# A change to a kernel

A Trainium2 kernel in raw Bass. Each change is traced through the code before it is run; then its result is given, and at the end why.

## The inputs

From the reference program:

~~~python
kernel_name = 'mk_conv_seq_d2_conv_nchw512_r2_399a17'
~~~

The reference program's inputs, by name, type and shape:

~~~text
x: float32 [16, 256, 32, 32]
L0_conv_theta_w: float32 [32, 256]
L0_conv_phi_w: float32 [32, 256]
L0_conv_g_w: float32 [128, 256]
L0_conv_o_w: float32 [256, 128]
L0_conv_gamma: float32 []
L1_conv_inhibition_filter: float32 [27]
~~~

## The kernel

This version passes the check below.

~~~python
from contextlib import ExitStack
import concourse.bass as bass
from concourse import mybir
ALU = mybir.AluOpType
ACT = mybir.ActivationFunctionType
AXIS = mybir.AxisListType
F32 = mybir.dt.float32
F32R = mybir.dt.float32r
P = 128
def attention_then_channel_filter(nc, x, theta_wT, phi_wT, g_wT, o_w, gamma, taps, out, ring):
    B, C, HW = x.shape
    K = theta_wT.shape[1]
    CG = g_wT.shape[1]
    SIDE = 32
    M = HW // 4
    TAPS = taps.shape[1]
    CT = C // P
    MT = M // P
    HALF = HW // 2
    NT = HALF // P
    RH = HALF // SIDE
    MH = M // 2
    R_SHIFT = 3 * K
    SHIFT_ROWS = 2 * 2 * NT
    K_AUG = R_SHIFT + SHIFT_ROWS
    REACH = TAPS // 2
    K_EDGE = 3 * 2 * REACH
    assert HW == SIDE * SIDE and C == 2 * P and CG == P and K == 32 and HALF == 512
    PAIRS = B // 2
    x_v = x.rearrange("b (t p) n -> b p t n", p=P)
    out_v = out.rearrange("b (t p) n -> b p t n", p=P)
    with ExitStack() as ctx:
        def sb(name, shape, dt=F32):
            return ctx.enter_context(nc.sbuf_tensor(name, shape, dt))
        def sem(name):
            return ctx.enter_context(nc.semaphore(name))
        tp_raw = sb("tp_raw", [P, CT, 2, K])
        g_raw = sb("g_raw", [P, CT, P])
        w_hi = sb("w_hi", [P, 2, CT, P], F32R)
        w_lo = sb("w_lo", [P, 2, CT, P], F32R)
        o_sb = sb("o_sb", [P, CT, CG])
        gamma_sb = sb("gamma_sb", [P, 1])
        taps_sb = sb("taps_sb", [1, TAPS])
        ring_sb = sb("ring_sb", [1, 2 * C])
        band_rev = sb("band_rev", [P, CT, C])
        band = sb("band", [P, CT, C])
        band_hi = sb("band_hi", [P, CT, C], F32R)
        band_lo = sb("band_lo", [P, CT, C], F32R)
        edge_w = sb("edge_w", [K_EDGE, CT * P], F32R)
        w2 = sb("w2", [P, C])
        w2_hi = sb("w2_hi", [P, C], F32R)
        w2_lo = sb("w2_lo", [P, C], F32R)
        ident = sb("ident", [P, P])
        own_tile = sb("own_tile", [SHIFT_ROWS, 2 * NT, P])
        ident_r = sb("ident_r", [P, P], F32R)
        x_raw = sb("x_raw", [P, 2, CT, HW])
        x_hi = sb("x_hi", [P, 2, CT, HW], F32R)
        x_lo = sb("x_lo", [P, 2, CT, HW], F32R)
        x_edge = sb("x_edge", [K_EDGE, 2, CT, HW], F32R)
        theta_aug = sb("theta_aug", [P, 2, HW], F32R)
        phi_aug = sb("phi_aug", [P, 2, M], F32R)
        phi_pool = sb("phi_pool", [2 * K, M])
        g_pool = sb("g_pool", [P, M])
        gT_hi = sb("gT_hi", [P, MT, CG], F32R)
        gT_lo = sb("gT_lo", [P, MT, CG], F32R)
        neg_max = sb("neg_max", [P, 2 * NT])
        exp_sum = sb("exp_sum", [P, 2 * NT])
        ln_sum = sb("ln_sum", [P, 2 * NT])
        shift = sb("shift", [P, 2 * NT])
        shift_parts = sb("shift_parts", [P, 2 * NT, 2], F32R)
        prob = sb("prob", [P, 2, MT, HALF])
        prob_hi = sb("prob_hi", [P, 2, MT, HALF], F32R)
        prob_lo = sb("prob_lo", [P, 2, MT, HALF], F32R)
        att_hi = sb("att_hi", [P, 2, HALF], F32R)
        att_lo = sb("att_lo", [P, 2, HALF], F32R)
        y = sb("y", [P, 2, CT, HW])
        psX = ctx.enter_context(nc.psum_tensor("psX", [P, 2, HALF], F32))
        psZ = ctx.enter_context(nc.psum_tensor("psZ", [P, 2, HALF], F32))
        psY = ctx.enter_context(nc.psum_tensor("psY", [P, 2, HALF], F32))
        psV = ctx.enter_context(nc.psum_tensor("psV", [P, 2, HALF], F32))
        scores_ps = [psX, psZ]
        thetaphi_ps = [psY[:, 0, :], psY[:, 1, :]]
        g_ps = [psV[:, 0, :], psY[:, 1, :]]
        att_ps = [psV[:, 1, :], psY[:, 0, :]]
        gT_ps = psY[:, 1, 0:MT * CG]
        out_ps = [[psV[:, 0, :], psV[:, 1, :]], [psY[:, 0, :], psY[:, 1, :]]]
        w2_ps = psV[:, 1, 0:C]
        shift_ps = psX[0:SHIFT_ROWS, 0, 0:P]
        proj_w_loaded = sem("proj_w_loaded")
        o_loaded = sem("o_loaded")
        taps_loaded = sem("taps_loaded")
        ring_zeroed = sem("ring_zeroed")
        ring_filled = sem("ring_filled")
        ring_ready = sem("ring_ready")
        ring_stored = sem("ring_stored")
        band_loaded = sem("band_loaded")
        band_ready = sem("band_ready")
        proj_w_hi_ready = sem("proj_w_hi_ready")
        proj_w_ready = sem("proj_w_ready")
        band_parts_ready = sem("band_parts_ready")
        edge_w_loaded = sem("edge_w_loaded")
        w2_done = sem("w2_done")
        w2_scaled = sem("w2_scaled")
        w2_parts_ready = sem("w2_parts_ready")
        ident_zeroed = sem("ident_zeroed")
        ident_ready = sem("ident_ready")
        ident_r_ready = sem("ident_r_ready")
        own_tile_ready = sem("own_tile_ready")
        phi_ones_ready = sem("phi_ones_ready")
        x0_loaded = [sem("x0_loaded0"), sem("x0_loaded1")]
        x_loaded = [sem("x_loaded0"), sem("x_loaded1")]
        x_hi_ready = [sem("x_hi_ready0"), sem("x_hi_ready1")]
        x_lo_ready = sem("x_lo_ready")
        x_edge_loaded = [sem("x_edge_loaded0"), sem("x_edge_loaded1")]
        thetaphi_done = sem("thetaphi_done")
        theta_hi_ready = sem("theta_hi_ready")
        theta_lo_ready = sem("theta_lo_ready")
        phi_pooled = sem("phi_pooled")
        phi_hi_ready = sem("phi_hi_ready")
        phi_ready = sem("phi_ready")
        g_done = sem("g_done")
        g_pooled = sem("g_pooled")
        gT_done = sem("gT_done")
        gT_hi_ready = sem("gT_hi_ready")
        gT_lo_ready = sem("gT_lo_ready")
        scores_done = sem("scores_done")
        neg_max_ready = sem("neg_max_ready")
        exp_sum_ready = sem("exp_sum_ready")
        ln_sum_ready = sem("ln_sum_ready")
        shift_ready = sem("shift_ready")
        shift_hi_ready = sem("shift_hi_ready")
        shift_parts_ready = sem("shift_parts_ready")
        shift_rows_done = sem("shift_rows_done")
        shift_rows_ready = sem("shift_rows_ready")
        scoresT_done = sem("scoresT_done")
        prob_ready = sem("prob_ready")
        prob_hi_ready = sem("prob_hi_ready")
        prob_lo_ready = sem("prob_lo_ready")
        att_done = sem("att_done")
        att_hi_ready = sem("att_hi_ready")
        att_lo_ready = sem("att_lo_ready")
        x_used = sem("x_used")
        out_done = sem("out_done")
        out_evacuated = sem("out_evacuated")
        y_stored = [sem("y_stored0"), sem("y_stored1")]
        block = ctx.enter_context(nc.Block())
        def upto(per_image, i, par, within):
            return i * (2 * per_image) + (par * per_image + within)
        def following(i, par):
            return (i, 1) if par == 0 else (i + 1, 0)
        def over_images(engine, image):
            image(0, 0)
            image(0, 1)
            with engine.Fori(1, PAIRS - 1) as i:
                image(i, 0)
                image(i, 1)
            image(PAIRS - 1, 0)
            image(PAIRS - 1, 1)
        def is_number(i):
            return isinstance(i, int)
        def has_next(i, par):
            return not (is_number(i) and i == PAIRS - 1 and par == 1)
        def has_next_but_one(i, par):
            return not (is_number(i) and i == PAIRS - 1)
        def is_first(i, par):
            return is_number(i) and i == 0 and par == 0
        @block.sync
        def _(sp):
            def load(i, par):
                sp.dma_start(x_raw[:, par], x_v[2 * i + par]).then_inc(x_loaded[par], 16)
            sp.dma_start(tp_raw[:, :, 0, :], theta_wT.rearrange("(t p) k -> p t k", p=P)).then_inc(proj_w_loaded, 16)
            sp.dma_start(tp_raw[:, :, 1, :], phi_wT.rearrange("(t p) k -> p t k", p=P)).then_inc(proj_w_loaded, 16)
            for h in range(2):
                cols = slice(h * HALF, (h + 1) * HALF)
                sp.dma_start(x_raw[:, 0, :, cols], x_v[0][:, :, cols]).then_inc(x0_loaded[h], 16)
            sp.dma_start(g_raw[:], g_wT.rearrange("(t p) k -> p t k", p=P)).then_inc(proj_w_loaded, 16)
            sp.wait_ge(ring_ready, 1)
            sp.dma_start(ring, ring_sb[0:1, :]).then_inc(ring_stored, 16)
            sp.wait_ge(ring_stored, 16)
            for t in range(CT):
                diagonals = bass.AP(tensor=ring.tensor, offset=t * P, ap=[[1, P], [1, C]])
                sp.dma_start(band_rev[:, t, :], diagonals).then_inc(band_loaded, 16)
            load(0, 1)
            def stack_edges(dst, loaded, parts):
                for n, part in enumerate(parts):
                    for e, rows in enumerate((slice(0, REACH), slice(P - REACH, P))):
                        row = (2 * n + e) * REACH
                        sp.dma_start(dst[row:row + REACH].bitcast(F32), part[rows].bitcast(F32)).then_inc(loaded, 16)
            def x_edges(i, par):
                sp.wait_ge(x_lo_ready, upto(2, i, par, 2))
                stack_edges(x_edge[:, par], x_edge_loaded[par], (x_hi[:, par], x_lo[:, par], x_hi[:, par]))
            sp.wait_ge(band_parts_ready, 2)
            hi, lo = (b[:, :, :].rearrange("p t c -> p (t c)")[:, P:P + CT * P] for b in (band_hi, band_lo))
            stack_edges(edge_w[:, :], edge_w_loaded, (hi, hi, lo))
            x_edges(0, 0)
            def image(i, par):
                if has_next(i, par):
                    x_edges(*following(i, par))
                if has_next_but_one(i, par):
                    sp.wait_ge(x_lo_ready, upto(2, i, par, 2))
                    load(i + 1, par)
                sp.wait_ge(out_evacuated, upto(4, i, par, 4))
                sp.dma_start(out_v[2 * i + par], y[:, par]).then_inc(y_stored[par], 16)
            over_images(sp, image)
            sp.wait_ge(y_stored[0], 16 * PAIRS)
            sp.wait_ge(y_stored[1], 16 * PAIRS)
        @block.gpsimd
        def _(pool):
            pool.dma_start(o_sb[:], o_w.rearrange("(t p) k -> p t k", p=P)).then_inc(o_loaded, 16)
            pool.dma_start(gamma_sb[:], gamma.partition_broadcast(P)).then_inc(o_loaded, 16)
            nc.gpsimd.memset(ident[:], 0.0).then_inc(ident_zeroed, 1)
            pool.wait_ge(ident_zeroed, 1)
            nc.gpsimd.affine_select(out=ident[:], in_=ident[:], compare_op=ALU.not_equal, fill=1.0, base=0,
                                    pattern=[[-1, P]], channel_multiplier=1).then_inc(ident_ready, 1)
            nc.gpsimd.memset(own_tile[:], 1.0).then_inc(own_tile_ready, 1)
            pool.wait_ge(own_tile_ready, 1)
            nc.gpsimd.affine_select(out=own_tile[:], in_=own_tile[:], compare_op=ALU.is_ge, fill=0.0, base=0,
                                    pattern=[[-2, 2 * NT], [0, P]], channel_multiplier=1).then_inc(own_tile_ready, 1)
            pool.wait_ge(own_tile_ready, 2)
            nc.gpsimd.affine_select(out=own_tile[:], in_=own_tile[:], compare_op=ALU.is_ge, fill=0.0, base=1,
                                    pattern=[[2, 2 * NT], [0, P]], channel_multiplier=-1).then_inc(own_tile_ready, 1)
            def x_low(i, par, h):
                cols = slice(h * HALF, (h + 1) * HALF)
                pool.wait_ge(x_hi_ready[h], upto(1, i, par, 1))
                nc.gpsimd.tensor_tensor(x_lo[:, par, :, cols], x_raw[:, par, :, cols],
                                        x_hi[:, par, :, cols].bitcast(F32), ALU.subtract).then_inc(x_lo_ready, 1)
            for h in range(2):
                x_low(0, 1, h)
            def image(i, par):
                if has_next_but_one(i, par):
                    for h in range(2):
                        x_low(i + 1, par, h)
            over_images(pool, image)
        @block.scalar
        def _(act):
            nc.scalar.preload_act_table_set("natural_log_exp_and_others")
            nc.scalar.preload_act_table_set("natural_log_exp_and_others")
            act.dma_start(taps_sb[:], taps).then_inc(taps_loaded, 16)
            def x_high(i, par, h):
                cols = slice(h * HALF, (h + 1) * HALF)
                act.wait_ge(x_loaded[par], 16 * (i + par))
                if not is_number(i) or i > 0:
                    act.wait_ge(x_used, upto(2, i, par, h - 3))
                nc.scalar.copy(x_hi[:, par, :, cols], x_raw[:, par, :, cols]).then_inc(x_hi_ready[h], 1)
            def theta_high(i, par, h):
                act.wait_ge(thetaphi_done, upto(2, i, par, h + 1))
                nc.scalar.copy(theta_aug[0:2 * K, par, h * HALF:(h + 1) * HALF],
                               thetaphi_ps[h][0:2 * K, :]).then_inc(theta_hi_ready, 1)
            def exp_sums(i, par, h):
                act.wait_ge(neg_max_ready, upto(2, i, par, h + 1))
                tiles = scores_ps[h][:, :, :].rearrange("p a (b m) -> p (a b) m", m=M)
                for t in range(NT):
                    col = h * NT + t
                    last = nc.scalar.activation(tiles[:, t, :], tiles[:, t, :], ACT.Exp,
                                                bias=neg_max[:, col:col + 1], accum_out=exp_sum[:, col:col + 1])
                last.then_inc(exp_sum_ready, 1)
            def ln_sums(i, par):
                act.wait_ge(exp_sum_ready, upto(2, i, par, 2))
                nc.scalar.activation(ln_sum[:], exp_sum[:], ACT.Ln).then_inc(ln_sum_ready, 1)
            def probabilities(i, par, h):
                act.wait_ge(scoresT_done, upto(2, i, par, h + 1))
                nc.scalar.activation(prob[:, h], scores_ps[h][:, :, :], ACT.Exp).then_inc(prob_ready, 1)
            def probabilities_high(i, par, h):
                nc.scalar.activation(prob_hi[:, h], scores_ps[h][:, :, :], ACT.Exp).then_inc(prob_hi_ready, 1)
            def att_high(i, par, h):
                act.wait_ge(att_done, upto(2, i, par, h + 1))
                nc.scalar.copy(att_hi[:, h, :], att_ps[h]).then_inc(att_hi_ready, 1)
            def out_of_psum(i, par, h, f):
                act.wait_ge(out_done, upto(4, i, par, 2 * h + f + 1))
                nc.scalar.copy(y[:, par, f, h * HALF:(h + 1) * HALF], out_ps[h][f]).then_inc(out_evacuated, 1)
            for h in range(2):
                act.wait_ge(x0_loaded[h], 16)
                cols = slice(h * HALF, (h + 1) * HALF)
                nc.scalar.copy(x_hi[:, 0, :, cols], x_raw[:, 0, :, cols]).then_inc(x_hi_ready[h], 1)
            for h in range(2):
                theta_high(0, 0, h)
            for h in range(2):
                x_high(0, 1, h)
            for h in range(2):
                exp_sums(0, 0, h)
            ln_sums(0, 0)
            def image(i, par):
                ni, npar = following(i, par)
                ahead = has_next(i, par)
                probabilities(i, par, 0)
                if ahead:
                    theta_high(ni, npar, 0)
                probabilities_high(i, par, 0)
                probabilities(i, par, 1)
                if ahead:
                    theta_high(ni, npar, 1)
                probabilities_high(i, par, 1)
                att_high(i, par, 0)
                if ahead:
                    exp_sums(ni, npar, 0)
                att_high(i, par, 1)
                if ahead:
                    exp_sums(ni, npar, 1)
                    ln_sums(ni, npar)
                if not (is_number(i) and i == 0):
                    act.wait_ge(y_stored[par], 16 * i)
                for f in range(CT):
                    out_of_psum(i, par, 0, f)
                if has_next_but_one(i, par):
                    x_high(i + 1, par, 1)
                for f in range(CT):
                    out_of_psum(i, par, 1, f)
            over_images(act, image)
        @block.vector
        def _(dve):
            nc.vector.memset(ring_sb[:], 0.0).then_inc(ring_zeroed, 1)
            nc.vector.memset(phi_aug[R_SHIFT:P, :, :].bitcast(F32), 1.0).then_inc(phi_ones_ready, 1)
            dve.wait_ge(taps_loaded, 16)
            dve.wait_ge(ring_zeroed, 1)
            mid = C - 1 - REACH
            nc.vector.tensor_copy(ring_sb[0:1, 0:REACH], taps_sb[0:1, TAPS - REACH:]).then_inc(ring_filled, 1)
            nc.vector.tensor_copy(ring_sb[0:1, mid + C:2 * C - 1], taps_sb[0:1, 0:REACH]).then_inc(ring_filled, 1)
            nc.vector.tensor_copy(ring_sb[0:1, mid:mid + TAPS], taps_sb[0:1, :]).then_inc(ring_filled, 1)
            dve.wait_ge(ring_filled, 3)
            nc.vector.tensor_scalar_add(ring_sb[0:1, C - 1:C], ring_sb[0:1, C - 1:C], 1.0).then_inc(ring_ready, 1)
            dve.wait_ge(proj_w_loaded, 3 * 16)
            twice = tp_raw[:, :, :, :].rearrange("p t a (r k) -> p (t a) r k", r=1).broadcast_to([P, 2 * CT, 2, K])
            tp_hi, tp_lo = (w[:, 0].rearrange("p t (a r k) -> p (t a) r k", a=2, r=2) for w in (w_hi, w_lo))
            nc.vector.tensor_copy(tp_hi, twice).then_inc(proj_w_hi_ready, 1)
            nc.vector.tensor_copy(w_hi[:, 1], g_raw[:]).then_inc(proj_w_hi_ready, 1)
            dve.wait_ge(proj_w_hi_ready, 2)
            nc.vector.tensor_tensor(tp_lo, twice, tp_hi.bitcast(F32), ALU.subtract).then_inc(proj_w_ready, 1)
            nc.vector.tensor_tensor(w_lo[:, 1], g_raw[:], w_hi[:, 1].bitcast(F32), ALU.subtract).then_inc(proj_w_ready, 1)
            def band_parts():
                dve.wait_ge(band_loaded, CT * 16)
                nc.vector.tensor_copy(band[:], band_rev[:, :, ::-1]).then_inc(band_ready, 1)
                dve.wait_ge(band_ready, 1)
                nc.vector.tensor_copy(band_hi[:], band[:]).then_inc(band_parts_ready, 1)
                dve.wait_ge(band_parts_ready, 1)
                nc.vector.tensor_tensor(band_lo[:], band[:], band_hi[:].bitcast(F32),
                                        ALU.subtract).then_inc(band_parts_ready, 1)
            def w2_parts():
                dve.wait_ge(w2_done, 1)
                dve.wait_ge(o_loaded, 2 * 16)
                nc.vector.tensor_scalar(w2[:], w2_ps, gamma_sb[:, 0:1], None, ALU.mult).then_inc(w2_scaled, 1)
                dve.wait_ge(w2_scaled, 1)
                nc.vector.tensor_copy(w2_hi[:], w2[:]).then_inc(w2_parts_ready, 1)
                dve.wait_ge(w2_parts_ready, 1)
                nc.vector.tensor_tensor(w2_lo[:], w2[:], w2_hi[:].bitcast(F32), ALU.subtract).then_inc(w2_parts_ready, 1)
            def x_high(i, par, h):
                cols = slice(h * HALF, (h + 1) * HALF)
                dve.wait_ge(x_loaded[par], 16 * (i + par))
                if not is_number(i) or i > 0:
                    dve.wait_ge(x_used, upto(2, i, par, h - 3))
                nc.vector.tensor_copy(x_hi[:, par, :, cols], x_raw[:, par, :, cols]).then_inc(x_hi_ready[h], 1)
            def pool2(dst, src):
                nonlocal_view = src.rearrange("p (r a c b) -> p r c a b", a=2, b=2, c=SIDE // 2)
                return nc.vector.tensor_reduce(dst.rearrange("p (r c) -> p r c", c=SIDE // 2), nonlocal_view,
                                               AXIS.XY, ALU.max)
            def theta_low(i, par, h):
                cols = slice(h * HALF, (h + 1) * HALF)
                dve.wait_ge(theta_hi_ready, upto(2, i, par, h + 1))
                nc.vector.tensor_tensor(theta_aug[2 * K:3 * K, par, cols], thetaphi_ps[h][0:K, :],
                                        theta_aug[0:K, par, cols].bitcast(F32), ALU.subtract).then_inc(theta_lo_ready, 1)
            def pool_phi(i, par, h):
                dve.wait_ge(thetaphi_done, upto(2, i, par, h + 1))
                pool2(phi_pool[:, h * MH:(h + 1) * MH], thetaphi_ps[h][2 * K:4 * K, :]).then_inc(phi_pooled, 1)
            def split_phi(i, par):
                dve.wait_ge(phi_pooled, upto(2, i, par, 2))
                nc.vector.tensor_copy(phi_aug[2 * K:3 * K, par, :], phi_pool[0:K, :])
                nc.vector.tensor_copy(phi_aug[0:2 * K, par, :], phi_pool[:, :]).then_inc(phi_hi_ready, 1)
                dve.wait_ge(phi_hi_ready, upto(1, i, par, 1))
                nc.vector.tensor_tensor(phi_aug[K:2 * K, par, :], phi_pool[K:2 * K, :],
                                        phi_aug[K:2 * K, par, :].bitcast(F32), ALU.subtract).then_inc(phi_ready, 1)
            def pool_g(i, par, h):
                dve.wait_ge(g_done, upto(2, i, par, h + 1))
                pool2(g_pool[:, h * MH:(h + 1) * MH], g_ps[h]).then_inc(g_pooled, 1)
            def split_gT(i, par):
                dve.wait_ge(gT_done, upto(1, i, par, 1))
                nc.vector.tensor_copy(gT_hi[:, :, :], gT_ps.rearrange("p (t c) -> p t c", t=MT)).then_inc(gT_hi_ready, 1)
                dve.wait_ge(gT_hi_ready, upto(1, i, par, 1))
                nc.vector.tensor_tensor(gT_lo[:, :, :], gT_ps.rearrange("p (t c) -> p t c", t=MT),
                                        gT_hi[:, :, :].bitcast(F32), ALU.subtract).then_inc(gT_lo_ready, 1)
            def maxima(i, par, h):
                dve.wait_ge(scores_done, upto(2, i, par, h + 1))
                tiles = scores_ps[h][:, :, :].rearrange("p a (b m) -> p (a b) m", m=M)
                nc.vector.tensor_reduce(neg_max[:, h * NT:(h + 1) * NT], tiles, AXIS.X, ALU.max,
                                        negate=True).then_inc(neg_max_ready, 1)
            def shifts(i, par):
                dve.wait_ge(ln_sum_ready, upto(1, i, par, 1))
                nc.vector.tensor_tensor(shift[:], neg_max[:], ln_sum[:], ALU.subtract).then_inc(shift_ready, 1)
                dve.wait_ge(shift_ready, upto(1, i, par, 1))
                nc.vector.tensor_copy(shift_parts[:, :, 0], shift[:]).then_inc(shift_hi_ready, 1)
                dve.wait_ge(shift_hi_ready, upto(1, i, par, 1))
                nc.vector.tensor_tensor(shift_parts[:, :, 1], shift[:], shift_parts[:, :, 0].bitcast(F32),
                                        ALU.subtract).then_inc(shift_parts_ready, 1)
            def shift_rows(i, par):
                dve.wait_ge(shift_rows_done, upto(1, i, par, 1))
                row = shift_ps[:, :].rearrange("q (o n) -> q o n", o=1).broadcast_to([SHIFT_ROWS, NT, P])
                rows = theta_aug[R_SHIFT:K_AUG, par, :].rearrange("q (t n) -> q t n", n=P)
                for h in range(2):
                    tiles = slice(h * NT, (h + 1) * NT)
                    nc.vector.tensor_tensor(rows[:, tiles, :], row, own_tile[:, tiles, :],
                                            ALU.mult).then_inc(shift_rows_ready, 1)
            def prob_low(i, par, h):
                dve.wait_ge(prob_ready, upto(2, i, par, h + 1))
                dve.wait_ge(prob_hi_ready, upto(2, i, par, h + 1))
                nc.vector.tensor_tensor(prob_lo[:, h], prob[:, h], prob_hi[:, h].bitcast(F32),
                                        ALU.subtract).then_inc(prob_lo_ready, 1)
            def att_low(i, par, h):
                dve.wait_ge(att_hi_ready, upto(2, i, par, h + 1))
                nc.vector.tensor_tensor(att_lo[:, h, :], att_ps[h], att_hi[:, h, :].bitcast(F32),
                                        ALU.subtract).then_inc(att_lo_ready, 1)
            for h in range(2):
                cols = slice(h * HALF, (h + 1) * HALF)
                dve.wait_ge(x_hi_ready[h], 1)
                nc.vector.tensor_tensor(x_lo[:, 0, :, cols], x_raw[:, 0, :, cols], x_hi[:, 0, :, cols].bitcast(F32),
                                        ALU.subtract).then_inc(x_lo_ready, 1)
            for h in range(2):
                pool_phi(0, 0, h)
                theta_low(0, 0, h)
            split_phi(0, 0)
            dve.wait_ge(ident_ready, 1)
            nc.vector.tensor_copy(ident_r[:], ident[:]).then_inc(ident_r_ready, 1)
            maxima(0, 0, 0)
            maxima(0, 0, 1)
            band_parts()
            for h in range(2):
                pool_g(0, 0, h)
            split_gT(0, 0)
            w2_parts()
            shifts(0, 0)
            dve.wait_ge(own_tile_ready, 3)
            shift_rows(0, 0)
            def image(i, par):
                ni, npar = following(i, par)
                ahead = has_next(i, par)
                if ahead:
                    pool_phi(ni, npar, 0)
                    theta_low(ni, npar, 0)
                prob_low(i, par, 0)
                if ahead:
                    pool_phi(ni, npar, 1)
                    theta_low(ni, npar, 1)
                    split_phi(ni, npar)
                prob_low(i, par, 1)
                if ahead:
                    pool_g(ni, npar, 0)
                    maxima(ni, npar, 0)
                att_low(i, par, 0)
                if ahead:
                    maxima(ni, npar, 1)
                    pool_g(ni, npar, 1)
                att_low(i, par, 1)
                if has_next_but_one(i, par):
                    x_high(i + 1, par, 0)
                if ahead:
                    split_gT(ni, npar)
                    shifts(ni, npar)
                    shift_rows(ni, npar)
            over_images(dve, image)
        @block.tensor
        def _(pe):
            def three(dst, w_parts, v_parts, first, last):
                (wh, wl), (vh, vl) = w_parts, v_parts
                nc.tensor.matmul(dst, wh, vh, start=first, stop=False)
                nc.tensor.matmul(dst, wh, vl, start=False, stop=False)
                return nc.tensor.matmul(dst, wl, vh, start=False, stop=last)
            def x_parts(par, t, h):
                cols = slice(h * HALF, (h + 1) * HALF)
                return x_hi[:, par, t, cols], x_lo[:, par, t, cols]
            def project(kind, dst, i, par, h, done):
                pe.wait_ge(x_lo_ready, upto(2, i, par, h + 1))
                for t in range(CT):
                    last = three(dst, (w_hi[:, kind, t, :], w_lo[:, kind, t, :]), x_parts(par, t, h),
                                 t == 0, t == CT - 1)
                last.then_inc(done, 1)
            def theta_phi(i, par, h):
                if not is_number(i) or i > 0:
                    pe.wait_ge(out_evacuated, upto(4, i, par, h - 5))
                project(0, thetaphi_ps[h], i, par, h, thetaphi_done)
            def g_projection(i, par, h):
                if h == 0 and (not is_number(i) or i > 0):
                    pe.wait_ge(out_evacuated, upto(4, i, par, -7))
                if h == 1:
                    pe.wait_ge(theta_lo_ready, upto(2, i, par, 2))
                    pe.wait_ge(phi_pooled, upto(2, i, par, 2))
                project(1, g_ps[h], i, par, h, g_done)
            def transpose_g(i, par):
                pe.wait_ge(g_pooled, upto(2, i, par, 2))
                for t in range(MT):
                    last = nc.tensor.transpose(gT_ps[:, t * CG:(t + 1) * CG], g_pool[:, t * P:(t + 1) * P], ident[:])
                last.then_inc(gT_done, 1)
            def scores(i, par, h):
                pe.wait_ge(theta_lo_ready, upto(2, i, par, h + 1))
                pe.wait_ge(phi_ready, upto(1, i, par, 1))
                if not is_first(i, par):
                    pe.wait_ge(prob_hi_ready, upto(2, i, par, h - 1))
                tiles = scores_ps[h][:, :, :].rearrange("p a (b m) -> p (a b) m", m=M)
                for t in range(NT):
                    n0 = h * HALF + t * P
                    last = nc.tensor.matmul(tiles[:, t, :], theta_aug[0:R_SHIFT, par, n0:n0 + P],
                                            phi_aug[0:R_SHIFT, par, :], start=True, stop=True)
                last.then_inc(scores_done, 1)
            def shifts_to_rows(i, par):
                pe.wait_ge(shift_parts_ready, upto(1, i, par, 1))
                nc.tensor.matmul(shift_ps, shift_parts[:, :, :].rearrange("p t s -> p (t s)"), ident_r[:],
                                 start=True, stop=True).then_inc(shift_rows_done, 1)
            def scores_transposed(i, par, h):
                pe.wait_ge(shift_rows_ready, upto(2, i, par, 2 if h == 0 else 2))
                for t in range(MT):
                    last = nc.tensor.matmul(scores_ps[h][:, t, :], phi_aug[0:K_AUG, par, t * P:(t + 1) * P],
                                            theta_aug[0:K_AUG, par, h * HALF:(h + 1) * HALF], start=True, stop=True)
                last.then_inc(scoresT_done, 1)
            def attend(i, par, h):
                if h == 0:
                    pe.wait_ge(gT_lo_ready, upto(1, i, par, 1))
                    if not is_first(i, par):
                        pe.wait_ge(out_evacuated, upto(4, i, par, -2))
                    else:
                        pe.wait_ge(w2_scaled, 1)
                else:
                    if has_next(i, par):
                        ni, npar = following(i, par)
                        pe.wait_ge(theta_lo_ready, upto(2, ni, npar, 1))
                        pe.wait_ge(phi_pooled, upto(2, ni, npar, 1))
                    else:
                        pe.wait_ge(out_evacuated, upto(4, i, par, -1))
                pe.wait_ge(prob_lo_ready, upto(2, i, par, h + 1))
                for t in range(MT):
                    last = three(att_ps[h], (gT_hi[:, t, :], gT_lo[:, t, :]), (prob_hi[:, h, t, :], prob_lo[:, h, t, :]),
                                 t == 0, t == MT - 1)
                last.then_inc(att_done, 1)
            def filter_x(i, par, h, f):
                if is_first(i, par) and h == 0 and f == 0:
                    pe.wait_ge(band_parts_ready, 2)
                    pe.wait_ge(edge_w_loaded, 6 * 16)
                cols = slice(f * P, (f + 1) * P)
                three(out_ps[h][f], (band_hi[:, f, cols], band_lo[:, f, cols]), x_parts(par, f, h), True, False)
                if h == 0 and f == 0:
                    pe.wait_ge(x_edge_loaded[par], 6 * 16 * (i + 1))
                other = 1 - f
                last = nc.tensor.matmul(out_ps[h][f], edge_w[:, other * P:(other + 1) * P],
                                        x_edge[:, par, other, h * HALF:(h + 1) * HALF], start=False, stop=False)
                if f == CT - 1:
                    last.then_inc(x_used, 1)
            def add_attention(i, par, h, f):
                if is_first(i, par) and h == 0 and f == 0:
                    pe.wait_ge(w2_parts_ready, 2)
                pe.wait_ge(att_lo_ready, upto(2, i, par, h + 1))
                cols = slice(f * P, (f + 1) * P)
                three(out_ps[h][f], (w2_hi[:, cols], w2_lo[:, cols]), (att_hi[:, h, :], att_lo[:, h, :]),
                      False, True).then_inc(out_done, 1)
            pe.wait_ge(proj_w_ready, 2)
            for h in range(2):
                theta_phi(0, 0, h)
            g_projection(0, 0, 0)
            pe.wait_ge(phi_ones_ready, 1)
            for h in range(2):
                scores(0, 0, h)
            g_projection(0, 0, 1)
            pe.wait_ge(ident_ready, 1)
            transpose_g(0, 0)
            pe.wait_ge(o_loaded, 2 * 16)
            pe.wait_ge(band_ready, 1)
            for t in range(CT):
                last = nc.tensor.matmul(w2_ps, o_sb[:, t, :], band[:, t, :], start=t == 0, stop=t == CT - 1)
            last.then_inc(w2_done, 1)
            pe.wait_ge(ident_r_ready, 1)
            shifts_to_rows(0, 0)
            def image(i, par):
                ni, npar = following(i, par)
                ahead = has_next(i, par)
                scores_transposed(i, par, 0)
                if ahead:
                    theta_phi(ni, npar, 0)
                scores_transposed(i, par, 1)
                if ahead:
                    theta_phi(ni, npar, 1)
                    g_projection(ni, npar, 0)
                attend(i, par, 0)
                if ahead:
                    g_projection(ni, npar, 1)
                    scores(ni, npar, 0)
                attend(i, par, 1)
                if ahead:
                    scores(ni, npar, 1)
                if ahead:
                    pe.wait_ge(g_pooled, upto(2, ni, npar, 1))
                filter_x(i, par, 0, 0)
                pe.wait_ge(att_lo_ready, upto(2, i, par, 1))
                filter_x(i, par, 0, 1)
                for f in range(CT):
                    add_attention(i, par, 0, f)
                if ahead:
                    transpose_g(ni, npar)
                pe.wait_ge(att_lo_ready, upto(2, i, par, 2))
                filter_x(i, par, 1, 0)
                if ahead:
                    pe.wait_ge(gT_lo_ready, upto(1, ni, npar, 1))
                filter_x(i, par, 1, 1)
                if ahead:
                    shifts_to_rows(ni, npar)
                for f in range(CT):
                    add_attention(i, par, 1, f)
            over_images(pe, image)
def kernel(x, L0_conv_theta_w, L0_conv_phi_w, L0_conv_g_w, L0_conv_o_w, L0_conv_gamma, L1_conv_inhibition_filter):
    import numpy as np
    import concourse.bacc as bacc
    from concourse.bass_utils import run_bass_kernel_spmd
    x = np.asarray(x)
    B, C, H, W = x.shape
    arrays = {
        "x": np.ascontiguousarray(x).reshape(B, C, H * W),
        "theta_wT": np.ascontiguousarray(np.asarray(L0_conv_theta_w).T),
        "phi_wT": np.ascontiguousarray(np.asarray(L0_conv_phi_w).T),
        "g_wT": np.ascontiguousarray(np.asarray(L0_conv_g_w).T),
        "o_w": np.ascontiguousarray(np.asarray(L0_conv_o_w)),
        "gamma": np.asarray(L0_conv_gamma).reshape(1),
        "taps": np.asarray(L1_conv_inhibition_filter).reshape(1, -1),
    }
    nc = bacc.Bacc("TRN2", target_bir_lowering=False, num_devices=1)
    aps = [nc.dram_tensor(name, a.shape, mybir.dt.from_np(a.dtype), kind="ExternalInput").ap()
           for name, a in arrays.items()]
    out = nc.dram_tensor("out", (B, C, H * W), F32, kind="ExternalOutput").ap()
    ring = nc.dram_tensor("ring", (1, 2 * C), F32, kind="Internal").ap()
    attention_then_channel_filter(nc, *aps, out, ring)
    got = run_bass_kernel_spmd(nc, [arrays], core_ids=[0])
    return got.results[0]["out"].reshape(B, C, H, W)
~~~

## The check

Each version is built for the chip and then run in the instruction-level simulator with its race detector on. The run must end, and the outputs must be finite and agree with the reference within bounds. A version can fail by a data race, a semaphore race, a deadlock, NaN or inf, wrong values, a read of memory that it has not written, or a refusal by the build. The simulator fills memory that was never written with NaN and refuses most reads of bytes that still belong to an earlier tile.

## Change 1, to the kernel above

~~~diff
--- before.py
+++ after.py
@@ -85,8 +85,11 @@
         gT_ps = psY[:, 1, 0:MT * CG]
         out_ps = [[psV[:, 0, :], psV[:, 1, :]], [psY[:, 0, :], psY[:, 1, :]]]
         w2_ps = psV[:, 1, 0:C]
-        shift_ps = psX[0:SHIFT_ROWS, 0, 0:P]
+        shift_ps = psZ[0:SHIFT_ROWS, 0, 0:P]
         proj_w_loaded = sem("proj_w_loaded")
+        g_w_loaded = sem("g_w_loaded")
+        g_w_hi_ready = sem("g_w_hi_ready")
+        g_w_ready = sem("g_w_ready")
         o_loaded = sem("o_loaded")
         taps_loaded = sem("taps_loaded")
         ring_zeroed = sem("ring_zeroed")
@@ -173,7 +176,7 @@
             for h in range(2):
                 cols = slice(h * HALF, (h + 1) * HALF)
                 sp.dma_start(x_raw[:, 0, :, cols], x_v[0][:, :, cols]).then_inc(x0_loaded[h], 16)
-            sp.dma_start(g_raw[:], g_wT.rearrange("(t p) k -> p t k", p=P)).then_inc(proj_w_loaded, 16)
+            sp.dma_start(g_raw[:], g_wT.rearrange("(t p) k -> p t k", p=P)).then_inc(g_w_loaded, 16)
             sp.wait_ge(ring_ready, 1)
             sp.dma_start(ring, ring_sb[0:1, :]).then_inc(ring_stored, 16)
             sp.wait_ge(ring_stored, 16)
@@ -318,14 +321,12 @@
             nc.vector.tensor_copy(ring_sb[0:1, mid:mid + TAPS], taps_sb[0:1, :]).then_inc(ring_filled, 1)
             dve.wait_ge(ring_filled, 3)
             nc.vector.tensor_scalar_add(ring_sb[0:1, C - 1:C], ring_sb[0:1, C - 1:C], 1.0).then_inc(ring_ready, 1)
-            dve.wait_ge(proj_w_loaded, 3 * 16)
+            dve.wait_ge(proj_w_loaded, 2 * 16)
             twice = tp_raw[:, :, :, :].rearrange("p t a (r k) -> p (t a) r k", r=1).broadcast_to([P, 2 * CT, 2, K])
             tp_hi, tp_lo = (w[:, 0].rearrange("p t (a r k) -> p (t a) r k", a=2, r=2) for w in (w_hi, w_lo))
             nc.vector.tensor_copy(tp_hi, twice).then_inc(proj_w_hi_ready, 1)
-            nc.vector.tensor_copy(w_hi[:, 1], g_raw[:]).then_inc(proj_w_hi_ready, 1)
-            dve.wait_ge(proj_w_hi_ready, 2)
+            dve.wait_ge(proj_w_hi_ready, 1)
             nc.vector.tensor_tensor(tp_lo, twice, tp_hi.bitcast(F32), ALU.subtract).then_inc(proj_w_ready, 1)
-            nc.vector.tensor_tensor(w_lo[:, 1], g_raw[:], w_hi[:, 1].bitcast(F32), ALU.subtract).then_inc(proj_w_ready, 1)
             def band_parts():
                 dve.wait_ge(band_loaded, CT * 16)
                 nc.vector.tensor_copy(band[:], band_rev[:, :, ::-1]).then_inc(band_ready, 1)
@@ -411,6 +412,10 @@
                 dve.wait_ge(x_hi_ready[h], 1)
                 nc.vector.tensor_tensor(x_lo[:, 0, :, cols], x_raw[:, 0, :, cols], x_hi[:, 0, :, cols].bitcast(F32),
                                         ALU.subtract).then_inc(x_lo_ready, 1)
+            dve.wait_ge(g_w_loaded, 16)
+            nc.vector.tensor_copy(w_hi[:, 1], g_raw[:]).then_inc(g_w_hi_ready, 1)
+            dve.wait_ge(g_w_hi_ready, 1)
+            nc.vector.tensor_tensor(w_lo[:, 1], g_raw[:], w_hi[:, 1].bitcast(F32), ALU.subtract).then_inc(g_w_ready, 1)
             for h in range(2):
                 pool_phi(0, 0, h)
                 theta_low(0, 0, h)
@@ -473,6 +478,8 @@
             def theta_phi(i, par, h):
                 if not is_number(i) or i > 0:
                     pe.wait_ge(out_evacuated, upto(4, i, par, h - 5))
+                elif par == 1:
+                    pe.wait_ge(*((theta_lo_ready, 1) if h == 0 else (gT_lo_ready, 1)))
                 project(0, thetaphi_ps[h], i, par, h, thetaphi_done)
             def g_projection(i, par, h):
                 if h == 0 and (not is_number(i) or i > 0):
@@ -502,7 +509,7 @@
                 nc.tensor.matmul(shift_ps, shift_parts[:, :, :].rearrange("p t s -> p (t s)"), ident_r[:],
                                  start=True, stop=True).then_inc(shift_rows_done, 1)
             def scores_transposed(i, par, h):
-                pe.wait_ge(shift_rows_ready, upto(2, i, par, 2 if h == 0 else 2))
+                pe.wait_ge(shift_rows_ready, upto(2, i, par, h + 1))
                 for t in range(MT):
                     last = nc.tensor.matmul(scores_ps[h][:, t, :], phi_aug[0:K_AUG, par, t * P:(t + 1) * P],
                                             theta_aug[0:K_AUG, par, h * HALF:(h + 1) * HALF], start=True, stop=True)
@@ -546,14 +553,16 @@
                 cols = slice(f * P, (f + 1) * P)
                 three(out_ps[h][f], (w2_hi[:, cols], w2_lo[:, cols]), (att_hi[:, h, :], att_lo[:, h, :]),
                       False, True).then_inc(out_done, 1)
-            pe.wait_ge(proj_w_ready, 2)
+            pe.wait_ge(proj_w_ready, 1)
             for h in range(2):
                 theta_phi(0, 0, h)
+            pe.wait_ge(g_w_ready, 1)
             g_projection(0, 0, 0)
             pe.wait_ge(phi_ones_ready, 1)
             for h in range(2):
                 scores(0, 0, h)
             g_projection(0, 0, 1)
+            theta_phi(0, 1, 0)
             pe.wait_ge(ident_ready, 1)
             transpose_g(0, 0)
             pe.wait_ge(o_loaded, 2 * 16)
@@ -561,17 +570,20 @@
             for t in range(CT):
                 last = nc.tensor.matmul(w2_ps, o_sb[:, t, :], band[:, t, :], start=t == 0, stop=t == CT - 1)
             last.then_inc(w2_done, 1)
+            pe.wait_ge(g_pooled, 1)
+            g_projection(0, 1, 0)
             pe.wait_ge(ident_r_ready, 1)
             shifts_to_rows(0, 0)
             def image(i, par):
                 ni, npar = following(i, par)
                 ahead = has_next(i, par)
                 scores_transposed(i, par, 0)
-                if ahead:
+                if ahead and not is_first(i, par):
                     theta_phi(ni, npar, 0)
                 scores_transposed(i, par, 1)
                 if ahead:
                     theta_phi(ni, npar, 1)
+                if ahead and not is_first(i, par):
                     g_projection(ni, npar, 0)
                 attend(i, par, 0)
                 if ahead:
~~~

### Trace

**Step 1, the hunks.**
- `shift_ps` moves from psX bank 0 to psZ bank 0, still partitions 0 to 15, 128 columns.
- Three new semaphores: `g_w_loaded`, `g_w_hi_ready`, `g_w_ready`.
- The `g_raw` load on SP increments `g_w_loaded` in place of `proj_w_loaded`.
- On DVE, `proj_w_loaded` is awaited at 32 and `proj_w_hi_ready` at 1; the two g-weight instructions leave this spot.
- They return after the `x_lo` halves of image (0,0), before `pool_phi(0, 0, 0)`.
- `theta_phi` gets a wait for (0,1): `theta_lo_ready` 1 for h=0, `gT_lo_ready` 1 for h=1.
- `scores_transposed` waits for `shift_rows_ready` at `h + 1`, where both halves had used 2.
- In the PE prologue, `proj_w_ready` is awaited at 1 and `g_w_ready` at 1; `theta_phi(0, 1, 0)` and `g_projection(0, 1, 0)` are issued early.
- In `image(0, 0)` those two calls are skipped.

**Step 2, weight counts.** `proj_w_loaded` now receives two DMAs, 32 in all, and the wait is 32. That is the full sum, so no partial completion can meet it. `g_w_loaded` has one DMA and a wait of 16. `tp_hi` increments `proj_w_hi_ready` to 1, DVE waits 1, and `tp_lo` makes `proj_w_ready` 1, which PE awaits. No line still asks for 2 or 48.

**Step 3, are the g weights ready before their first read?** The first reader is `g_projection(0, 0, 0)` with `w_hi[:, 1]` and `w_lo[:, 1]`. `pe.wait_ge(g_w_ready, 1)` stands immediately before it. The increment is on the `w_lo[:, 1]` subtract, which itself follows `dve.wait_ge(g_w_hi_ready, 1)`. While DVE writes kind 1, PE may be reading kind 0 of the same tensors. The byte ranges `[:, 0]` and `[:, 1]` are disjoint. Later projections come after this wait on the same queue.

**Step 4, does the moved DVE pair close a cycle?** DVE waits for `x_hi_ready[h]` at 1, which ACT gives after `x0_loaded`, and then for `g_w_loaded`. SP issues the `g_raw` load before its wait on `ring_ready`. PE needs `proj_w_ready` and `x_lo_ready`, both incremented before the g pair. Nothing in this chain waits on PE.

**Step 5, early `theta_phi(0, 1, 0)`: operands.** It waits for `x_lo_ready` at 0+2+1 = 3. The first two increments are DVE's. The third is Pool's `x_low(0, 1, 0)`, which waits for `x_hi_ready[0]` at 2. Could Pool's increment arrive before DVE's second? ACT issues `x_high(0, 1, 0)` only after `theta_high(0, 0, 1)`, which waits for `thetaphi_done` 2, and that needs `x_lo_ready` 2. The order is therefore forced. `x_high(0, 1, 0)` also needs `x_loaded[1]` at 16. SP issues `load(0, 1)` after the ring and diagonal DMAs, which depend only on DVE's first instructions. No dependence on later PE work exists, so PE is released.

**Step 6, early `theta_phi(0, 1, 0)`: psY bank 0.** Its earlier readers are `theta_high(0,0,0)`, `pool_phi(0,0,0)` and `theta_low(0,0,0)`. `theta_low` waits for `theta_hi_ready` 1, covering ACT. PE has also passed `phi_ready` 1 in `scores(0, 0, h)`, and DVE reached that only after `phi_pooled` 2. All three readers are finished. DVE may read psY bank 1 in `pool_g(0, 0, 1)` meanwhile, a different bank. The next writer of bank 0 is `attend(0, 0, 1)`, which waits for `theta_lo_ready` 3 and `phi_pooled` 3. Those cover the readers of the new result.

**Step 7, `theta_phi(0, 1, 1)`: psY bank 1.** That bank held `g_ps[1]`, then `gT_ps`. `transpose_g(0, 0)` waits for `g_pooled` 2. `split_gT` reads gT twice, its second read incrementing `gT_lo_ready` to 1, after the wait on `gT_hi_ready`. The new wait covers both reads. `split_gT(0, 0)` precedes `w2_parts` on DVE and needs only `gT_done`, so it is reachable.

**Step 8, early `g_projection(0, 1, 0)`: psV bank 0.** The old content is `g_ps[0]` of (0,0), read by `pool_g(0, 0, 0)`; `g_pooled` 1 marks its end. The weighted product `w2_ps` lives in bank 1, so DVE's `w2_parts` and ACT meet no bank conflict and no `start` flag clears it. The next writer of bank 0 is `filter_x(0, 0, 0, 0)`, behind `g_pooled` at 0+2+1 = 3, which is the pooling of the new result. `g_done` counts 1, 2, 3 in the order (0,0,0), (0,0,1), (0,1,0), matching DVE's waits.

**Step 9, is either call doubled or lost?** In `image(0, 0)` `is_first` is true: `theta_phi(…,0)` and `g_projection(…,0)` are skipped while `theta_phi(0,1,1)` remains. In `image(0, 1)` and inside the `Fori` `is_first` is false. At (0,1) the next image is (1,0); `out_evacuated` is awaited at 8−5 = 3, the evacuation of psY bank 0 of image (0,0). At (15,1)-like last images `ahead` is false, as coded. `thetaphi_done` runs 1,2,3,4 in order, and `theta_high(0,1,0)` expects 3. It comes after `probabilities(0,0,0)` on ACT, and PE does not need it before `scores_transposed(0,0,0)`, so no cycle.

**Step 10, `shift_ps` in psZ: write side.** `shifts_to_rows` waits for `shift_parts_ready`. Behind it lie `ln_sum_ready`, then `exp_sum_ready` 2, then both halves' `exp_sums`. So ACT's in-place exponentials in psZ are over, and so are DVE's `maxima` reads. The scores in psZ are no longer wanted, since `scores_transposed` recomputes them with `start=True`.

**Step 11, the read side with the looser wait.** `shift_rows` issues two products, each reading `shift_ps` and incrementing `shift_rows_ready`. At value 1, PE starts `scores_transposed(…, 0)`, writing psX banks 0 and 1, while DVE's second product may read psZ bank 0. With the old placement that would have collided; now the tensors differ. PE reads `theta_aug[0:112, par, 0:512]`; the second product writes rows 96 to 111, columns 512 to 1023. Product h=0 covers `tiles` 0 to 3, columns 0 to 511, exactly what PE reads.
For h=1 the wait is 2, so psZ is overwritten only after both reads. For a middle trip (i,par), the value is 4i+2par+1 or +2, and earlier images give exactly 4i+2par before it. Increments all come from DVE in order.

**Step 12, did anything lean on the old value 2?** ACT's `probabilities(…,0)` reads psX and writes `prob[:, 0]`; its earlier reader `prob_low` of the preceding image is ahead of both `shift_rows` products on DVE. `prob_hi` was read by `attend`, earlier on PE. `scores(ni, 1)` writes psZ after `prob_hi_ready` 2, and `scoresT` 1 stands between it and any earlier `shift_ps` read.

**Step 13, legality.** The `shift_ps` operand keeps its partition start 0 and its size within one bank. The product still has one PSUM and one SBUF input. Three more semaphores keep the list below the 256 on the core, of which some are reserved.

**Step 14, weighing.** No fault was found. The riskiest new access is the second `shift_rows` product reading psZ bank 0 while PE runs ahead; `pe.wait_ge(shift_rows_ready, upto(2, i, par, h + 1))` at h=1, with the move off psX, closes it. The PE calls of steps 5 to 8 are closed by `theta_lo_ready`, `gT_lo_ready` and `g_pooled`. The forecast is that the version passes.

Verdict before the run: it passes the check (chance of passing: 93 in 100).

### Result

The version passed the check.

## Why change 1 passed

A near version failed with a data race:

~~~text
PsumBankConflict: PSUM bank conflict (core 0): PE WRITE(psX) and the earlier DVE READ(psX) both use PSUM bank 0, partitions 0-31, and nothing orders them: the earlier instruction is DVE instruction #37 and engine PE is only synchronized with DVE instructions through #36.
Prior Instruction I-590 : DVE TensorTensor out=[dt.float32r@theta_aug_set+197120:[[2048, 16], [1, 512]]] in=[dt.float32@psX_set:[[1024, 16], [0, 4], [1, 128]], dt.float32@own_tile_set+512:[[1024, 16], [1, 512]]] op=AluOpType.mult  update:S[shift_rows_ready]++1
[cut]
~~~

From that version to this one:

~~~diff
--- before.py
+++ after.py
@@ -86,5 +86,5 @@
         out_ps = [[psV[:, 0, :], psV[:, 1, :]], [psY[:, 0, :], psY[:, 1, :]]]
         w2_ps = psV[:, 1, 0:C]
-        shift_ps = psX[0:SHIFT_ROWS, 0, 0:P]
+        shift_ps = psZ[0:SHIFT_ROWS, 0, 0:P]
         proj_w_loaded = sem("proj_w_loaded")
         g_w_loaded = sem("g_w_loaded")
~~~

The riskiest place is the wait `upto(2, i, par, h + 1)` in `scores_transposed`. At h=0 it lets PE start after the first of the two `shift_rows` products, while the second may still read `shift_ps`. PE then writes `scores_ps[0]`, both banks of psX. The line that keeps this right is `shift_ps = psZ[0:SHIFT_ROWS, 0, 0:P]`: the late read lies in psZ, which PE overwrites only at h=1, after the wait has reached the second increment.

The near version differs by that line alone, with `shift_ps` in psX. Its message names the pair: PE WRITE(psX) against DVE instruction #37, whose input `own_tile_set+512` marks the second product (tiles 4 to 7). PE was synchronized only through #36, which fits the first product. The unmodified kernel also kept `shift_ps` in psX, but waited for 2 in both halves.

The data needs no second product at h=0: PE reads `theta_aug` columns 0 to 511, which the first product fills, while the second fills 512 to 1023.

The deciding rule is in the message and the PSUM page: two engines on one bank and quadrant must be ordered, whatever the addresses. The page reports a hardware error and wrong read data for such overlaps; the near version on a chip is not run.

The trace in hindsight. The forecast was right. Step 11 decided it: it found the second product reading while PE runs ahead, and said the old psX placement would have collided, which the near version's message confirms. Recounted values hold: K_AUG is 96 + 16 = 112, the waits are 4i+2par+1 and +2, and `out_evacuated` for (1,0), h=0 is 8−5 = 3. Step 9's "(15,1)-like last images" has the number of pairs wrong: with 16 images `PAIRS = B // 2` is 8, so the last image is (7,1); the argument does not use it. The pass supports steps 5 to 8, where the PE calls rest on `theta_lo_ready`, `gT_lo_ready` and `g_pooled`, for the simulated schedule.

To carry over. When a PE wait is lowered to admit it after the first of several reads of a PSUM tile, check that the tile shares no bank and quadrant with what PE writes next, and that the later reads are awaited before PE overwrites their bank.
